# A change to a kernel

A Trainium2 kernel in Tile. Each change is traced through the code before it is run; then its result is given, and at the end why.

## The inputs

The reference program's inputs, by name, type and shape:

~~~text
x: float32 [2, 1024, 256]
cond_2048: float32 [2, 512]
cond_1024: float32 [2, 256]
mask_BxS_ik0: int32 [2, 1024]
mask_BxS_ff1: float32 [2, 1024]
L0_cond_ln_g: float32 [256]
L0_cond_ln_b: float32 [256]
L0_cond_ada_w: float32 [768, 512]
L0_cond_ada_b: float32 [768]
L0_cond_in_proj_w: float32 [1024, 256]
L0_cond_conv_w: float32 [512, 4]
L0_cond_conv_b: float32 [512]
L0_cond_x_proj_w: float32 [96, 512]
L0_cond_dt_proj_w: float32 [512, 64]
L0_cond_dt_proj_b: float32 [512]
L0_cond_A_log: float32 [512, 16]
L0_cond_D_param: float32 [512]
L0_cond_out_proj_w: float32 [256, 512]
L1_cond_norm1_g: float32 [256]
L1_cond_norm1_b: float32 [256]
L1_cond_norm2_g: float32 [256]
L1_cond_norm2_b: float32 [256]
L1_cond_Wx: float32 [512, 256]
L1_cond_bx: float32 [512]
L1_cond_Wz: float32 [512, 256]
L1_cond_bz: float32 [512]
L1_cond_Wf: float32 [256, 512]
L1_cond_bf: float32 [256]
L1_cond_Wada: float32 [768, 512]
L1_cond_bada: float32 [768]
L1_cond_Wc1: float32 [512, 512]
L1_cond_bc1: float32 [512]
L1_cond_Wc2: float32 [512, 512]
L1_cond_bc2: float32 [512]
L1_cond_Wdbc1: float32 [96, 512]
L1_cond_Wdt1: float32 [512, 64]
L1_cond_bdt1: float32 [512]
L1_cond_Alog1: float32 [512, 16]
L1_cond_Dp1: float32 [512]
L1_cond_Wdbc2: float32 [96, 512]
L1_cond_Wdt2: float32 [512, 64]
L1_cond_bdt2: float32 [512]
L1_cond_Alog2: float32 [512, 16]
L1_cond_Dp2: float32 [512]
L2_cond_norm_scale: float32 [256]
L2_cond_norm_bias: float32 [256]
L2_cond_Wq: float32 [256, 256]
L2_cond_bq: float32 [256]
L2_cond_Wk: float32 [256, 256]
L2_cond_bk: float32 [256]
L2_cond_Wv: float32 [256, 256]
L2_cond_bv: float32 [256]
L2_cond_film_emb_W: float32 [512, 512]
L2_cond_film_emb_b: float32 [512]
L2_cond_film_norm_scale: float32 [256]
L2_cond_film_norm_bias: float32 [256]
L2_cond_film_out_W: float32 [256, 256]
L2_cond_film_out_b: float32 [256]
L3_cond_norm_w: float32 [256]
L3_cond_norm_b: float32 [256]
L3_cond_q_w: float32 [256, 256]
L3_cond_q_b: float32 [256]
L3_cond_k_w: float32 [256, 256]
L3_cond_k_b: float32 [256]
L3_cond_v_w: float32 [256, 256]
L3_cond_v_b: float32 [256]
L3_cond_emb_w: float32 [512, 512]
L3_cond_emb_b: float32 [512]
L3_cond_sb_norm_w: float32 [256]
L3_cond_sb_norm_b: float32 [256]
L3_cond_out_w: float32 [256, 256]
L3_cond_out_b: float32 [256]
~~~

## The kernel

This version passes the check below. Parts that the changes do not touch are left out, as marked.

~~~python
from contextlib import ExitStack
import concourse.bass as bass
import concourse.tile as tile
from concourse import mybir
from concourse._compat import with_exitstack
from concourse.bass import ts
from concourse.bass_utils import run_bass_kernel_spmd
from concourse.masks import make_identity
F32 = mybir.dt.float32
I32 = mybir.dt.int32
AF = mybir.ActivationFunctionType
ALU = mybir.AluOpType
AX = mybir.AxisListType
B, T, D, DI, N, R = 2, 1024, 256, 512, 16, 64
H, DH = 16, 16
P = 128
NT = T // P
NS, DS = 4, 32
# ... lines 19 to 25 stand in the diff
for _name, _n in (
    ("ln_g0", 2), ("ln_b0", 2), ("ada_b0", 4), ("conv_w", 16), ("conv_b", 4),
    ("dt_b0", 4), ("D0", 4), ("Alog0", 64),
    ("n2g", 2), ("n2b", 2), ("bx", 4), ("bz", 4), ("bc1", 4), ("bc2", 4),
    ("dt_b1", 4), ("dt_b2", 4), ("D1", 4), ("D2", 4), ("Alog1", 64), ("Alog2", 64),
    ("ng2", 2), ("nb2", 2), ("bk2", 2), ("bv2", 2), ("emb_b2", 4), ("fg2", 2), ("fb2", 2),
    ("ng3", 2), ("nb3", 2), ("bq3", 4), ("bk3", 4), ("emb_b3", 4), ("fg3", 2), ("fb3", 2),
# ... lines 33 to 36 left out
_ROWS = {n: i for i, n in enumerate(("bf1", "bq2", "bo2", "bv3", "bo3"))}
@with_exitstack
def kernel_body(ctx: ExitStack, tc: tile.TileContext, a: dict, out: bass.AP):
    nc = tc.nc
    const = ctx.enter_context(tc.tile_pool(name="const", bufs=1))
    wp = ctx.enter_context(tc.tile_pool(name="wp", bufs=1))
    act = ctx.enter_context(tc.tile_pool(name="act", bufs=15))
    hbp = ctx.enter_context(tc.tile_pool(name="hbp", bufs=8))
    small = ctx.enter_context(tc.tile_pool(name="small", bufs=2))
    dram = ctx.enter_context(tc.tile_pool(name="dram", bufs=1, space=bass.MemoryType.DRAM))
    home = [act]
    def abuf(shape=(P, T), dtype=F32, pool=None):
        return (pool or home[0]).tile(list(shape), dtype, tag="act", name="act_t")
    psum = []
    def wide():
        return psum[-1].tile([P, T], F32, tag="dA", name="dA_t", bufs=2)
    def bank(tag=None):
# ... lines 54 to 60 stand in the diff
        return dram.tile(list(shape), F32, tag=name, name=name)
    work = [0]
    def mm(o, w, x, **kw):
        work[0] += x.shape[-1]
        nc.tensor.matmul(o, w, x, **kw)
# ... lines 66 to 71 stand in the diff
    nc.sync.dma_start(cT, a["condT"])
    mcol_i = const.tile([P, B * NT], I32, tag="mcol_i", name="mcol_i")
    nc.sync.dma_start(mcol_i, a["mask_i_cols"])
    ident = const.tile([P, P], F32, tag="ident", name="ident")
    make_identity(nc, ident)
# ... lines 77 to 84 left out
    blk3 = blk.rearrange("p (j i) -> p j i", i=DH)
    nc.gpsimd.affine_select(
        out=blk3, in_=blk3, compare_op=ALU.is_ge, fill=0.0, base=0,
        pattern=[[-DH, 8], [0, DH]], channel_multiplier=1,
# ... lines 89 to 94 left out
    nc.vector.tensor_reduce(fold, ident.rearrange("p (c n) -> p c n", n=NS), AX.X, ALU.add)
    keep = const.tile([P, B * NT], F32, tag="keep", name="keep")
    nc.vector.tensor_scalar(keep, mcol_i, 1.0, None, ALU.not_equal)
    def col(name, i=0, n=1):
        at, size = _COLS[name]
        assert i + n <= size
        return cols[:, at + i : at + i + n]
    def row(name):
        t = small.tile([P, D], F32, tag="row", name="row", bufs=1)
        nc.sync.dma_start(t, a["rows"][0, ts(_ROWS[name], D)].partition_broadcast(P))
        return t
    negA = []
    for i in range(3):
        t = const.tile([P, 64], F32, tag=f"negA{i}", name=f"negA{i}")
        nc.scalar.activation(t, col(f"Alog{i}", 0, 64), AF.Exp)
        nc.vector.tensor_scalar_mul(t, t, -1.0)
# ... lines 111 to 116 stand in the diff
        tiles = []
        for k in range(4):
            t = abuf((P, width))
            nc.sync.dma_start(t, a[name][ts(k, P), :width])
            tiles.append(t)
        return tiles
    def cond_cols(w, bias, n, aff):
        o = const.tile([P, n, B], F32, tag=f"cc_{bias}", name=f"cc_{bias}")
        ps = bank()
        for c in range(n):
            for k in range(4):
                mm(
                    ps[:, c * B : (c + 1) * B], w[k][:, ts(c, P)], sc[:, k, :],
# ... lines 130 to 132 left out
        nc.vector.tensor_tensor(
            o, ps[:, : n * B].rearrange("p (c b) -> p c b", b=B),
# ... lines 135 to 139 left out
        ps = bank()
# ... lines 141 to 162 left out
    cond = {"gate1": [], "s1": [], "o1": []}
    def cond_first():
        w = load_k("ada_w0", 2 * D)
        for _ in cond_cols(w, "ada_b0", 4, (2, 0, "ln_g0", "ln_b0", "aff0")):
# ... lines 167 to 181 left out
    def cond_later():
# ... lines 183 to 190 left out
        for b in range(B):
# ... lines 192 to 194 left out
            yield from cond_rows(w, scb, brow, 2 * D, b, f"gate1_{b}", cond["gate1"])
            o, s = made
            t = small_t((P, 2, D), "t2", 1)[:, 0, :]
            nc.gpsimd.tensor_scalar(s, s, 1.0, None, ALU.add)
            nc.gpsimd.tensor_tensor(t, s, g1[:, 1, :], ALU.mult)
            nc.gpsimd.tensor_tensor(o, o, t, ALU.add)
            nc.gpsimd.tensor_tensor(s, s, g1[:, 0, :], ALU.mult)
            cond["s1"].append(s)
            cond["o1"].append(o)
            yield
    def cond_last():
        for i in (2, 3):
            w = load_k(f"emb_w{i}", 2 * D)
            yield 4 * T
            yield from cond_cols(
# ... lines 210 to 227 stand in the diff
    def pipe(*pairs):
        last = None
        for make, use in pairs:
            if last is not None:
                last[0](last[1])
                if mode["part"]:
                    yield
            last = (use, make())
            yield
        last[0](last[1])
        yield
    def stats(src, mv):
        for j in range(4):
            st = small_t((P, 6), "st", 4)
            nc.vector.bn_stats(st, src[:, j, :])
            nc.vector.bn_aggr(mv[:, j, :], st)
    def root(mv):
        r = small_t((P, mv.shape[1]), "rstd", 4)
        nc.scalar.activation(r, mv[:, :, 1], AF.Ln, bias=eps)
        nc.scalar.activation(r, r, AF.Exp, scale=-0.5)
# ... lines 248 to 256 left out
    def scaled(src, r, q):
        o = abuf((P, 4, D))
        for j in range(4):
            nc.scalar.activation(
                o[:, j, :], src[:, j, :], AF.Identity,
                bias=q[:, j : j + 1], scale=r[:, j : j + 1],
# ... lines 263 to 276 left out
    def silu(t):
        nc.scalar.activation(t, t, AF.Silu)
        nc.scalar.preload_act_table_set("natural_log_exp_and_others")
    def channels(src, dst, func, scale, bias, halves=(0, 1)):
        def turn(i, c):
            ps = bank()
            for j in range(4):
                flip(ps[:, ts(j, P)], src[halves.index(i)][:, j, ts(c, P)])
            return ps
        def take(i, c, ps):
            nc.scalar.activation(
                dst[c][:, ts(i, 512)], ps, AF.Identity, bias=bias(c), scale=scale(c)
            )
        yield from pipe(*(
            (lambda i=i, c=c: turn(i, c), lambda ps, i=i, c=c: take(i, c, ps))
            for i in halves for c in range(2)
        ))
        if func is AF.Silu:
            done = slice(512 * halves[0], 512 * halves[-1] + 512)
# ... lines 296 to 303 stand in the diff
                ps, w[k // 2][:, k % 2, ts(m, P)], src[k][:, ts(ch, 512)],
                start=(k == 0), stop=(k == n - 1),
            )
        return ps
    def projected(w, src, func, bias, res, keep=True, to=None, count=None):
        def take(m, ch, ps):
            if ch == 0:
                res.append(abuf())
            kw = {} if bias is None else {"bias": bias(m)}
            nc.scalar.activation(res[-1][:, ts(ch, 512)], ps, AF.Identity, **kw)
        def leave(m):
# ... lines 315 to 325 stand in the diff
            take(m, 0, ps)
            ps = project(w, src, m, 1)
            yield
            take(m, 1, ps)
            if m < 3:
                ps = project(w, src, m + 1, 0)
            if func is AF.Silu:
# ... lines 333 to 335 left out
    def by_position(w, src, t2, bias=None):
        ps = bank().rearrange("p (t d) -> p t d", t=2)
        n = len(src)
        for i in range(2):
            for k in range(n):
                mm(
                    ps[:, i, :], src[k][:, ts(2 * t2 + i, P)], w[:, k, :],
                    start=(k == 0), stop=(bias is None and k == n - 1),
                )
            if bias is not None:
                mm(ps[:, i, :], ones, bias[0:1, :], start=False, stop=True)
        return ps
    def twice(v, n=2):
        return v.unsqueeze(1).to_broadcast([P, n, D])
    def diag(v, name=None, out=None):
        t = small_t((P, P), name) if out is None else out
        nc.scalar.activation(t, ident, AF.Identity, scale=v)
        return t
    def ssm_inputs(key, u, w_xp, w_dt, dt_b, st):
        dbl = abuf((R + 2 * N, T))
        def low(ch):
            ps = bank()
            for k in range(4):
                mm(
                    ps[: R + 2 * N, :], w_xp[:, k, :], u[k][:, ts(ch, 512)],
                    start=(k == 0), stop=(k == 3),
                )
# ... lines 363 to 373 stand in the diff
            mm(ps, w_dt[:, ts(d, P)], dbl[:R, ts(ch, 512)], start=True, stop=True)
            return ps
        def parts(d, ch, ps, dt, dtu):
            nc.scalar.activation(dt[:, ts(ch, 512)], ps, AF.Abs, bias=col(dt_b, d))
            nc.scalar.activation(dtu[:, ts(ch, 512)], ps, AF.Relu, bias=col(dt_b, d))
        ps = high(0, 0)
        yield
        for d in range(4):
            dt, dtu = abuf(), abuf()
            parts(d, 0, ps, dt, dtu)
            ps = high(d, 1)
            yield
            parts(d, 1, ps, dt, dtu)
            yield
            nc.scalar.activation(dt, dt, AF.Exp, scale=-1.0)
            nc.scalar.activation(dt, dt, AF.Ln, bias=one)
            if d < 3:
# ... lines 391 to 410 stand in the diff
            o, xn, AF.Identity, lambda c: s0[:, c, b : b + 1], lambda c: o0[:, c, b : b + 1]
        )
        w_xp, w_dt = weight("xp_w0", 4, R + 2 * N), weight64("dt_w0")
# ... lines 414 to 420 stand in the diff
            def conv(ch):
                ps = bank()
                for j in range(4):
                    lag = j if ch == 0 else 0
                    mm(
# ... lines 426 to 429 left out
            def shifted(ch, ps):
                nc.scalar.activation(t[:, ts(ch, 512)], ps, AF.Identity, bias=col("conv_b", m))
            yield from pipe(
                (lambda: project(w_in[:1], xn, m, 0), lambda ps: nc.scalar.copy(xin[:, :512], ps)),
                (lambda: project(w_in[:1], xn, m, 1), lambda ps: nc.scalar.copy(xin[:, 512:], ps)),
                (lambda: conv(0), lambda ps: shifted(0, ps)),
# ... lines 436 to 454 stand in the diff
                wz, mz, AF.Identity, lambda m: col(f"bc{i}", m), z, True, st["u"]
# ... lines 456 to 469 stand in the diff
                nc.vector.tensor_tensor(v, v, twice(cond["s1"][b], 4), ALU.mult)
                nc.gpsimd.tensor_tensor(v, v, twice(cond["o1"][b], 4), ALU.add)
                yield
            o = []
            yield from normed(skip, o)
# ... lines 475 to 481 stand in the diff
                o, xn, AF.Identity, lambda c: col("n2g", c), lambda c: col("n2b", c)
            )
            yield from projected(
                w_z, xn, AF.Identity, lambda m: col("bz", m), mz
            )
            wz1 = way(1)
            st2["g"] = dbuf((DI, T), f"g1{b}")
            yield from projected(
                w_x, xn, AF.Silu, lambda m: col("bx", m), [], False, st2["g"], st2["gates"]
            )
            wz2.append(way(2))
            yield from one_way(1, st1, wz1)
        def second():
# ... lines 495 to 519 stand in the diff
            self.soon = []
            self.credit = 0
        def add(self, *steps):
            self.queue.extend(steps)
        def first(self, steps, slots):
            self.soon.append([slots, steps])
        def step(self):
            while self.queue:
                at = work[0]
                try:
                    least = next(self.queue[0])
                    return max(work[0] - at, least or mode["least"])
                except StopIteration:
# ... lines 533 to 538 stand in the diff
                    self.soon.remove(v)
                    self.queue.insert(0, v[1])
            self.credit = min(self.credit + columns, 2 * T)
            while self.queue and self.credit > 0:
# ... lines 543 to 548 stand in the diff
                self.step()
    behind = Behind()
    class Scan:
        def __init__(self, key, nA, Dp, rev, gate, add=None):
            self.st = {"key": key, "have": [], "gates": []}
            self.nA, self.Dp, self.rev, self.gate, self.add = nA, Dp, rev, gate, add
            self.bc = [[None] * NK, [None] * NK]
            self.sp, self.ys, self.rest = {}, {}, {}
        def load_bc(self, k):
            for w in range(2):
                t = bcp.tile([P, T], F32, tag="bc", name="bc")
                at = w * N + k * NS
                nc.sync.dma_start(
                    t,
                    self.st["bc"][at : at + NS, :].unsqueeze(0).to_broadcast([DS, NS, T]),
                )
                self.bc[w][k] = t
# ... lines 566 to 583 left out
        def halves(self, dram_t, d, cp):
# ... lines 585 to 592 left out
        def decay(self, c, k):
            dA = wide()
            at = c * NK + k
# ... lines 596 to 601 left out
        def tile(self, c, k, dA, e):
            far = k % 2 == 1 and c % 2 == 0
# ... lines 604 to 625 left out
        def fold(self, d, cp, k, es):
            for ch in range(2):
                for j, e in enumerate(es):
                    at = 64 * ch + DS * j
                    nc.tensor.matmul(
                        self.ys[d, cp][at : at + DS, :], fold, e[:, ts(ch, 512)],
                        start=False, stop=(k == NK - 1),
                    )
        def finish(self, d, cp):
            t = yp.tile([P, 512], F32, tag="y", name="y")
            if self.gate:
                nc.vector.tensor_tensor(t, self.ys[d, cp], self.rest[d]["g"], ALU.mult)
            else:
                nc.scalar.copy(t, self.ys[d, cp])
# ... lines 640 to 647 stand in the diff
        ]
        made = {"decay": {}, "inputs": {}}
        def ahead(n, kind):
            if n < 2 * len(pairs):
                i, d, cp, k = pairs[n // 2]
                made[kind][n] = getattr(scans[i], kind)(4 * d + 2 * cp + n % 2, k)
        def fold(p):
            i, d, cp, k = pairs[p]
            if k == 0:
                scans[i].begin(d, cp)
            scans[i].fold(d, cp, k, [made["inputs"].pop(2 * p + j) for j in range(2)])
        def following(p):
            q = p - pairs[p][3] + NK
            if q < len(pairs):
                i, d, cp, _ = pairs[q]
                return scans[i], 4 * d + 2 * cp
        s = scans[0]
        behind.until(lambda: s.st["have"])
# ... lines 666 to 673 left out
        ahead(0, "decay")
        ahead(0, "inputs")
        ahead(1, "inputs")
        ahead(2, "inputs")
        for p, (i, d, cp, k) in enumerate(pairs):
# ... lines 679 to 684 stand in the diff
            if k == 2 and cp == 1:
                if d < 3:
                    s.load_rest(d + 1)
                elif nxt:
                    nxt[0].load_rest(0)
            ahead(2 * p + 3, "inputs")
            ahead(2 * p + 1, "decay")
            behind.slot(rates[i])
# ... lines 693 to 695 left out
            if ended and not scans[ended[0]].gate:
                scans[ended[0]].finish(*ended[1:])
            s.tile(4 * d + 2 * cp, k, made["decay"].pop(2 * p), made["inputs"][2 * p])
            if ended:
                if scans[ended[0]].gate:
                    scans[ended[0]].finish(*ended[1:])
                if ended[0] < i:
                    after[i - 1]()
            if k == 3:
                s.load_gate(d, cp)
# ... lines 706 to 709 left out
            if k == 1 and nxt:
                nxt[0].load_spread(nxt[1] + 1, 1)
            behind.slot(rates[i])
            s.tile(4 * d + 2 * cp + 1, k, made["decay"].pop(2 * p + 1), made["inputs"][2 * p + 1])
            if final and i + 1 < len(scans):
# ... lines 715 to 723 stand in the diff
        hT = [abuf() for _ in range(2)]
        yield from channels(
# ... lines 726 to 750 stand in the diff
        nc.vector.tensor_scalar(mneg, mneg_i, 1.0, NEG, ALU.is_equal, ALU.mult)
        kp = [abuf((P, 4, D)) for _ in range(2)]
        for c in range(2):
            kT = abuf()
            def masked(ch, ps):
                nc.vector.scalar_tensor_tensor(
                    kT[:, ts(ch, 512)], ps, col("bk2", c), mneg[:, ts(ch, 512)],
                    ALU.add, ALU.add,
                )
            yield from pipe(*(
                (lambda ch=ch: project(w_k, xn, c, ch), lambda ps, ch=ch: masked(ch, ps))
                for ch in range(2)
            ))
            mx = small_t((P, 1), "kmx")
            nc.vector.tensor_reduce(mx, kT, AX.X, ALU.max, negate=True)
            yield
            sm = small_t((P, 1), "ksm")
# ... lines 768 to 792 left out
        yield from pipe(*(
            (lambda t2=t2: by_position(w_vo[:, :, 0:D], xn, t2),
             lambda ps, t2=t2: kept(t2, ps))
# ... lines 796 to 800 left out
        for t2 in range(NT // 2):
# ... lines 802 to 826 left out
        at = small.tile([P, 2, P], F32, tag="at", name="at", bufs=1)
# ... lines 828 to 843 left out
        def outer(t2):
            ps = bank()
            for i in range(2):
                for c in range(2):
                    mm(
                        ps[:, ts(2 * i + c, P)], qT[c][:, ts(2 * t2 + i, P)], at[:, c, :],
# ... lines 850 to 852 left out
        def divided(t2, ps):
            nc.vector.tensor_tensor(
                y[t2 // 2][:, ts(t2 % 2, 2), :].rearrange("p t (h e) -> p (t h) e", e=DH),
                ps.rearrange("p (h e) -> p h e", e=DH),
                rq[:, ts(t2, 2), :].rearrange("p t h -> p (t h)").unsqueeze(2)
                .to_broadcast([P, 2 * H, DH]),
                ALU.mult,
            )
        yield from pipe(*(
            (lambda t2=t2: outer(t2), lambda ps, t2=t2: divided(t2, ps))
# ... lines 863 to 869 stand in the diff
        r_bv3 = row("bv3")
        vs = []
        def zeros():
            for _ in range(NT // 2):
                v = abuf((P, 2, H, 32))
# ... lines 875 to 881 stand in the diff
            nc.vector.tensor_tensor(ps, ps, twice(r_bv3), ALU.add)
            for i in range(2):
                nc.scalar.activation(
                    vs[t2][:, i, :, 0:DH], ps[:, i, :].rearrange("p (h e) -> p h e", e=DH),
                    AF.Identity, scale=col("mask3", b * NT + 2 * t2 + i),
                )
            st["v"].append(vs[t2])
        yield from pipe(*(
            (lambda t2=t2: by_position(w_v, xn, t2),
             lambda ps, t2=t2: masked(t2, ps))
            for t2 in range(NT // 2)
        ))
        nc.vector.tensor_scalar(mrow, mrow, 1.0, 1e6, ALU.subtract, ALU.mult)
        for g in range(4):
            qa, ka = [abuf(pool=act if b else None) for _ in range(2)]
            def put(o, ch, bias, ps):
                nc.scalar.activation(o[:, ts(ch, 512)], ps, AF.Identity, bias=bias)
            yield from pipe(
                *((lambda ch=ch: project(w_q, xn, g, ch),
                   lambda ps, ch=ch: put(qa, ch, col("bq3", g), ps)) for ch in range(2)),
# ... lines 902 to 909 stand in the diff
        y = [abuf((P, 4, D))]
        def turn(t):
            ps = bank()
            for g in range(4):
                flip(ps[:, ts(g, P)], st["y"][g][:, ts(t, P)])
            return ps
        def divide(t, ps):
            pv = ps.rearrange("p (h e) -> p h e", e=32)
            rs = small_t((P, H, 1), "rs")
            nc.vector.reciprocal(rs, pv[:, :, DH : DH + 1])
            nc.vector.tensor_tensor(
                y[0][:, t % 4, :].rearrange("p (h e) -> p h e", e=DH),
                pv[:, :, 0:DH], rs.to_broadcast([P, H, DH]), ALU.mult,
            )
        yield from pipe(*(
# ... lines 925 to 928 left out
    def attention(sts, done):
        groups = [(b, g) for b in range(B) for g in range(4)]
        mx, mh = {}, {}
        def qk(n):
# ... lines 933 to 935 left out
        def score(n, step, j, top):
            qa, ka = qk(n)
            r = slice(32 * j, 32 * j + 32)
            at, wide_at = divmod(step, 2) if top else divmod(step, NT)[::-1]
# ... lines 940 to 950 left out
        def maxima(n, half):
# ... lines 952 to 961 left out
            qa = qk(n)[0]
# ... lines 963 to 968 left out
        def sums(part, n, step, es):
# ... lines 970 to 973 left out
            for j in range(4):
                at = (j % 2) * 512 + part * 256
# ... lines 976 to 986 left out
        for n in range(-1, len(groups)):
# ... lines 988 to 990 left out
            for step in range(2 * NT):
# ... lines 992 to 998 left out
                for part in range(2):
# ... lines 1000 to 1018 left out
                    if late is not None:
                        sums(part, *late)
                        if part == 1 and late[0] % 4 == 3 and late[1] == NT - 1:
                            done(late[0] // 4, 0)
                        if part == 1:
                            late = None
                    behind.slot(rate)
                if has_e:
                    late = (n, step, es)
                if step == 2:
                    half1 = None
            if has_m:
                half1 = maxima(n + 1, 1)
            if n in (3, 7):
                for part in range(2):
                    sums(part, *late)
# ... lines 1035 to 1042 stand in the diff
    sts = [{"v": [], "qk": [], "y": []} for _ in range(B)]
    with ExitStack() as s:
        bcp, spread, fin, yp = [
            s.enter_context(tc.tile_pool(name=n, bufs=k))
            for n, k in (("bcp", 8), ("spread", 3), ("fin", 1), ("yp", 2))
        ]
        psum.append(s.enter_context(tc.tile_pool(name="psS", bufs=1, space=bass.MemoryType.PSUM)))
        s00 = Scan("00", negA[0], "D0", False, True)
        s01 = Scan("01", negA[0], "D0", False, True)
        s10 = Scan("10", negA[1], "D1", False, False)
        s20 = Scan("20", negA[2], "D2", True, True, s10)
# ... lines 1054 to 1109 stand in the diff
    f = {k: np.asarray(v) for k, v in i.items()}
    def cols(v):
        return v.reshape(-1, P).T
    def cols2(v):
        return v.reshape(-1, P, v.shape[1]).transpose(1, 0, 2).reshape(P, -1)
    def states(v):
        o = v.reshape(DI // DS, DS, NK, NS).transpose(1, 3, 0, 2)
        return o.reshape(P, -1)
    def heads(v, const_at=None):
        o = np.zeros((*v.shape[:-1], H, 32), v.dtype)
        o[..., :DH] = v.reshape(*v.shape[:-1], H, DH)
        if const_at is not None:
# ... lines 1122 to 1187 left out
~~~

## The check

Each version is built for the chip and then run in the instruction-level simulator with its race detector on. The run must end, and the outputs must be finite and agree with the reference within bounds. A version can fail by a data race, a semaphore race, a deadlock, NaN or inf, wrong values, a read of memory that it has not written, or a refusal by the build. The simulator fills memory that was never written with NaN and refuses most reads of bytes that still belong to an earlier tile. Tile gives a tile its slot at its first write; tiles of one tag take their slots in the order in which the code first writes them, while other ready work may be reordered; a deadlock over slots is found when the kernel is built.

## Change 1, to the kernel above

~~~diff
--- before.py
+++ after.py
@@ -19,7 +19,7 @@
 NK = N // NS
 EPS = 1e-5
 NEG = -1e30
-RATES = (1350, 1550, 1150, 1050, 1150, 1150)
+RATES = (1350, 1500, 1150, 1050, 1250, 1250)
 RATES3 = (640, 400)
 _COLS = {}
 _NCOLS = 0
@@ -54,7 +54,7 @@
         tag = tag or mode["bank"]
         return psum[-1].tile([P, 512], F32, tag=tag, name=f"{tag}_t", bufs=banks[tag])
     banks = {"bank": 2, "ys": 2, "av": 1, "sc": 6}
-    mode = {"bank": "bank", "part": False, "least": 640}
+    mode = {"bank": "bank", "part": False, "tail": False, "least": 640}
     def hb():
         return hbp.tile([P, T], F32, tag="hb", name="hb_t")
     def dbuf(shape, name):
@@ -66,6 +66,20 @@
     def flip(o, x):
         work[0] += P // 2
         nc.tensor.transpose(o, x, ident)
+    delayed = []
+    def later(slots, what):
+        if mode["tail"]:
+            what()
+        else:
+            delayed.append([slots, what])
+    def flush(slots=None):
+        for v in list(delayed):
+            v[0] -= 1
+            if slots is None or v[0] <= 0:
+                delayed.remove(v)
+                v[1]()
+    def save(slots, to, t):
+        later(slots, lambda: nc.sync.dma_start(to, t))
     cols = const.tile([P, _NCOLS], F32, tag="cols", name="cols")
     nc.sync.dma_start(cols, a["cols"])
     cT = const.tile([P, 4, B], F32, tag="cT", name="cT")
@@ -111,6 +125,7 @@
         negA.append(t)
     sc = const.tile([P, 4, B], F32, tag="sc", name="sc")
     nc.scalar.activation(sc, cT, AF.Silu)
+    nc.scalar.preload_act_table_set("natural_log_exp_and_others")
     def small_t(shape, tag, bufs=2):
         return small.tile(list(shape), F32, tag=tag, name=tag, bufs=bufs)
     def load_k(name, width):
@@ -210,18 +225,23 @@
                 w, f"emb_b{i}", 4, (0, 2, f"fg{i}", f"fb{i}", f"aff{i}")
             )
             yield
-    def weight(name, k, width, at=0, k0=0):
+    def weight(name, k, width, at=0, k0=0, slots=0, tag=None):
         t = wp.tile(
-            [P, k, width], F32, tag=f"w{k * width}", name=f"w_{name}",
-            bufs=4 if k * width == 1024 else 1,
+            [P, k, width], F32, tag=tag or f"w{k * width}", name=f"w_{name}",
+            bufs=4 if tag is None and k * width == 1024 else 1,
         )
-        nc.sync.dma_start(
-            t, a[name].rearrange("(k p) m -> p k m", p=P)[:, k0 : k0 + k, at : at + width]
-        )
+        src = a[name].rearrange("(k p) m -> p k m", p=P)[:, k0 : k0 + k, at : at + width]
+        if slots:
+            save(slots, t, src)
+        else:
+            nc.sync.dma_start(t, src)
         return t
-    def weight64(name):
+    def weight64(name, slots=0):
         t = wp.tile([R, DI], F32, tag="dt", name=f"w_{name}")
-        nc.sync.dma_start(t, a[name])
+        if slots:
+            save(slots, t, a[name])
+        else:
+            nc.sync.dma_start(t, a[name])
         return t
     def positions(src, i):
         return src[ts(i, 512), :].rearrange("(t p) d -> p t d", p=P)
@@ -296,8 +316,8 @@
             nc.scalar.activation(dst[0][:, done], dst[0][:, done], func)
             silu(dst[1][:, done])
             yield
-    def project(w, src, m, ch):
-        ps = bank()
+    def project(w, src, m, ch, ps=None):
+        ps = bank() if ps is None else ps
         n = len(src)
         for k in range(n):
             mm(
@@ -315,11 +335,11 @@
             if func is AF.Silu:
                 silu(res[-1])
             if to is not None:
-                nc.sync.dma_start(to[ts(m, P), :], res[-1])
+                save(2, to[ts(m, P), :], res[-1])
             if not keep:
                 res.pop()
             if count is not None:
-                count.append(m)
+                later(2, lambda: count.append(m))
         ps = project(w, src, 0, 0)
         yield
         for m in range(4):
@@ -363,11 +383,22 @@
             return ps
         def take(ch, ps):
             nc.scalar.copy(dbl[:, ts(ch, 512)], ps[: R + 2 * N, :])
-        yield from pipe(*(
-            (lambda ch=ch: low(ch), lambda ps, ch=ch: take(ch, ps)) for ch in range(2)
-        ))
+        if key == "00":
+            pss = [bank() for _ in range(2)]
+            for k in range(4):
+                for ch in range(2):
+                    mm(
+                        pss[ch][: R + 2 * N, :], w_xp[:, k, :], u[k][:, ts(ch, 512)],
+                        start=(k == 0), stop=(k == 3),
+                    )
+            for ch in range(2):
+                take(ch, pss[ch])
+        else:
+            yield from pipe(*(
+                (lambda ch=ch: low(ch), lambda ps, ch=ch: take(ch, ps)) for ch in range(2)
+            ))
         st["bc"] = dbuf((2 * N, T), f"bc_{key}")
-        nc.sync.dma_start(st["bc"], dbl[R : R + 2 * N, :])
+        save(2, st["bc"], dbl[R : R + 2 * N, :])
         st["dt"] = dbuf((2, DI, T), f"dt_{key}")
         def high(d, ch):
             ps = bank()
@@ -391,20 +422,23 @@
                 ps = high(d + 1, 0)
             yield
             nc.gpsimd.tensor_tensor(dt, dt, dtu, ALU.add)
-            nc.sync.dma_start(st["dt"][0, ts(d, P), :], dt)
+            save(3, st["dt"][0, ts(d, P), :], dt)
             if key != "00":
                 yield
             nc.gpsimd.tensor_tensor(dtu, dt, u[d], ALU.mult)
-            nc.sync.dma_start(st["dt"][1, ts(d, P), :], dtu)
-            st["have"].append(d)
+            save(3, st["dt"][1, ts(d, P), :], dtu)
+            later(3, lambda d=d: st["have"].append(d))
     def layer0(b, st):
         xt = [abuf((P, 4, D)) for _ in range(2)]
         for i in range(2):
             nc.sync.dma_start(xt[i], positions(a["x"][b], i))
-        w_in = [weight("in_w", 2, DI, i * DI) for i in range(2)]
+        if b:
+            w_in = [weight("in_w", 2, DI, i * DI) for i in range(2)]
         yield
         o = []
         yield from normed(xt, o)
+        if not b:
+            w_in = [weight("in_w", 2, DI, i * DI) for i in range(2)]
         xn = [abuf() for _ in range(2)]
         s0, o0 = cond["aff0"]
         yield from channels(
@@ -414,7 +448,25 @@
         u = []
         st["u"] = dbuf((DI, T), f"u0{b}")
         st["g"] = dbuf((DI, T), f"g0{b}")
-        for m in range(4):
+        for m in range(4 if b == 0 else 0):
+            ps, t = wide(), abuf()
+            for ch in range(2):
+                project(w_in[:1], xn, m, ch, ps[:, ts(ch, 512)])
+            nc.scalar.activation(
+                t, ps, AF.Identity, bias=col("conv_b", m), scale=col("conv_w", 4 * m + 3)
+            )
+            for j in range(1, 4):
+                nc.vector.scalar_tensor_tensor(
+                    t[:, j:], ps[:, : T - j], col("conv_w", 4 * m + 3 - j), t[:, j:],
+                    ALU.mult, ALU.add,
+                )
+            nc.scalar.activation(t, t, AF.Silu)
+            save(2, st["u"][ts(m, P), :], t)
+            u.append(t)
+            yield
+        if b == 0:
+            nc.scalar.preload_act_table_set("natural_log_exp_and_others")
+        for m in range(4 if b else 0):
             dgs = abuf((P, 4, P))
             dg = [diag(col("conv_w", 4 * m + j), out=dgs[:, j, :]) for j in range(4)]
             xin, t = abuf(), abuf()
@@ -436,19 +488,19 @@
                 (lambda: conv(1), lambda ps: shifted(1, ps)),
             )
             silu(t)
-            nc.sync.dma_start(st["u"][ts(m, P), :], t)
+            save(2, st["u"][ts(m, P), :], t)
             u.append(t)
         yield from ssm_inputs(f"0{b}", u, w_xp, w_dt, "dt_b0", st)
         yield from projected(
             w_in[1:], xn, AF.Silu, None, [], False, st["g"], st["gates"]
         )
-    def layer1(b, x0, st1, st2):
+    def layer1(b, st1, st2):
         mz = []
         xn = []
         def way(i):
             return [weight(f"c{i}_w", 2, DI, 0, k) for k in (0, 2)]
         def one_way(i, st, wz):
-            w_xp, w_dt = weight(f"xp_w{i}", 4, R + 2 * N), weight64(f"dt_w{i}")
+            w_xp, w_dt = weight(f"xp_w{i}", 4, R + 2 * N, slots=2), weight64(f"dt_w{i}", 2)
             st["u"] = dbuf((DI, T), f"u{i}{b}")
             z = []
             yield from projected(
@@ -456,14 +508,9 @@
             )
             yield from ssm_inputs(f"{i}{b}", z, w_xp, w_dt, f"dt_b{i}", st)
         def first():
-            while not written[b]:
-                yield 2 * T
-            xt = [abuf((P, 4, D)) for _ in range(2)]
-            for i in range(2):
-                nc.sync.dma_start(xt[i], positions(x0, i))
+            xt = yield from halves_of(x_of[1][b])
             w_z, w_x = [[weight("xz_w", 2, DI, at)] for at in (DI, 0)]
             st1["x"] = dbuf((T, D), f"x1{b}")
-            yield 4 * T
             skip = []
             yield from normed(xt, skip)
             for v in skip:
@@ -475,7 +522,7 @@
             for i, v in enumerate(skip):
                 nc.gpsimd.tensor_tensor(v, v, twice(cond["gate1"][b], 4), ALU.mult)
                 nc.gpsimd.tensor_tensor(xt[i], xt[i], v, ALU.add)
-                nc.sync.dma_start(positions(st1["x"], i), xt[i])
+                save(3, positions(st1["x"], i), xt[i])
                 yield
             xn.extend(abuf() for _ in range(2))
             yield from channels(
@@ -495,25 +542,25 @@
             yield from one_way(2, st2, wz2[0])
         wz2 = []
         return first(), second()
-    def residual(y, w, bias, src, dst, t2s=range(NT // 2)):
-        far = bias is not None and mode["part"]
-        def part(v, t2):
-            return v[ts(t2, 2 * P), :].rearrange("(t p) d -> p t d", p=P)
-        def make(t2):
-            xr = small_t((P, 2, D), "xr")
-            nc.sync.dma_start(xr, part(src, t2))
+    def load_src(src, bias, halves=(0, 1)):
+        far = bias is not None and mode["tail"]
+        xt = [abuf((P, 4, D)) for _ in halves]
+        for i, t in zip(halves, xt):
+            nc.sync.dma_start(t, positions(src, i))
             if far:
-                nc.gpsimd.tensor_tensor(xr, xr, twice(bias), ALU.add)
-            return xr, by_position(w, y, t2, None if far else bias)
-        def use(t2, v):
-            xr, ps = v
+                nc.gpsimd.tensor_tensor(t, t, twice(bias, 4), ALU.add)
+        return xt, None if far else bias
+    def residual(y, w, xt, bias, dst, t2s=range(NT // 2)):
+        def use(t2, ps):
+            xr = xt[(t2 - t2s[0]) // 2][:, ts(t2 % 2, 2), :]
             nc.vector.tensor_tensor(xr, xr, ps, ALU.add)
-            nc.sync.dma_start(part(dst, t2), xr)
+            save(2, dst[ts(t2, 2 * P), :].rearrange("(t p) d -> p t d", p=P), xr)
         return pipe(*(
-            (lambda t2=t2: make(t2), lambda v, t2=t2: use(t2, v)) for t2 in t2s
+            (lambda t2=t2: by_position(w, y, t2, bias), lambda ps, t2=t2: use(t2, ps))
+            for t2 in t2s
         ))
     x0 = [dbuf((T, D), f"x0{b}") for b in range(B)]
-    written, ready = [False] * B, [False] * B
+    x_of = {n: [[] for _ in range(B)] for n in (1, 2, 3)}
     class Behind:
         def __init__(self):
             self.queue = []
@@ -533,6 +580,7 @@
                     self.queue.pop(0)
             return 0
         def slot(self, columns):
+            flush(1)
             for v in list(self.soon):
                 v[0] -= 1
                 if v[0] <= 0:
@@ -543,6 +591,9 @@
                 self.credit -= self.step()
         def until(self, done):
             while not done():
+                if delayed:
+                    flush()
+                    continue
                 while self.soon:
                     self.queue.insert(0, self.soon.pop(0)[1])
                 assert self.queue
@@ -640,8 +691,8 @@
             if "y" not in self.st:
                 self.st["y"] = dbuf((DI, T), f"y_{self.st['key']}")
             for ch, dst in enumerate(self.halves(self.st["y"], d, cp)):
-                nc.sync.dma_start(dst, t[ts(ch, 64), :])
-    def chain(scans, rates, after):
+                save(1, dst, t[ts(ch, 64), :])
+    def chain(scans, rates, early, after):
         pairs = [
             (i, d, cp, k)
             for i in range(len(scans)) for d in range(4) for cp in range(2) for k in range(NK)
@@ -679,6 +730,8 @@
             s = scans[i]
             nxt = following(p)
             final = d == 3 and cp == 1
+            if d == 3 and cp == 0 and k == 0:
+                early[i]()
             if k == 0 and nxt:
                 for w in range(2):
                     nxt[0].load_spread(nxt[1], w)
@@ -715,9 +768,10 @@
                 scans[i + 1].load_bc(k)
         fold(len(pairs) - 1)
         scans[-1].finish(3, 1)
-        after[-1]()
+        flush()
     def stylize(b, y, aff, w_o, bias, src, dst, halves=(0, 1)):
         s, o = cond[aff]
+        xt, bias = load_src(src, bias, halves)
         yn = []
         yield from normed(y, yn)
         y.clear()
@@ -726,25 +780,31 @@
             yn, hT, AF.Silu, lambda c: s[:, c, b : b + 1], lambda c: o[:, c, b : b + 1], halves
         )
         yield from residual(
-            hT, w_o, bias, src, dst, range(2 * halves[0], 2 * halves[-1] + 2)
+            hT, w_o, xt, bias, dst, range(2 * halves[0], 2 * halves[-1] + 2)
         )
-    def normed_channels(src, g, bias, xn, then=lambda: None):
-        xb = [abuf((P, 4, D)) for _ in range(2)]
-        for i in range(2):
-            nc.sync.dma_start(xb[i], positions(src, i))
-        yield 4 * T
+    def hand_over(src, there):
+        def load():
+            xt = [abuf((P, 4, D)) for _ in range(2)]
+            for i in range(2):
+                nc.sync.dma_start(xt[i], positions(src, i))
+            there.extend(xt)
+        later(4, load)
+    def halves_of(there):
+        while not there:
+            yield 2 * T
+        return list(there)
+    def normed_channels(there, g, bias, xn, then=lambda: None):
+        xb = yield from halves_of(there)
         o = []
         yield from normed(xb, o)
         then()
         xn.extend(abuf() for _ in range(2))
         yield from channels(o, xn, AF.Identity, lambda c: col(g, c), lambda c: col(bias, c))
     def layer2(b, src, dst):
-        while not ready[b]:
-            yield 2 * T
         w_qk, w_vo = [weight("w2", 2, 2 * D, 2 * i * D) for i in range(2)]
         w_k = [w_qk[:, :, D:]]
         xn = []
-        yield from normed_channels(src, "ng2", "nb2", xn)
+        yield from normed_channels(x_of[2][b], "ng2", "nb2", xn)
         mneg_i, mneg = abuf((P, T), I32), abuf()
         nc.sync.dma_start(mneg_i, a["mask_i"][b].partition_broadcast(P))
         yield 2 * T
@@ -863,7 +923,8 @@
             for t2 in range(NT // 2)
         ))
         yield from stylize(b, y, "aff2", w_vo[:, :, D:], row("bo2"), src, dst)
-    def layer3(b, src, st):
+        hand_over(dst, x_of[3][b])
+    def layer3(b, st):
         xn = []
         w_q, w_k = [[weight("qk_w3", 2, DI, at)] for at in (0, DI)]
         w_v = weight("vo_w3", 2, D)
@@ -875,7 +936,7 @@
                 nc.gpsimd.memset(v, 0.0)
                 nc.gpsimd.memset(v[:, :, :, DH : DH + 1], 1.0)
                 vs.append(v)
-        yield from normed_channels(src, "ng3", "nb3", xn, zeros)
+        yield from normed_channels(x_of[3][b], "ng3", "nb3", xn, zeros)
         mrow = abuf((4, T))
         nc.sync.dma_start(mrow, a["mask_f"][b].partition_broadcast(4))
         def masked(t2, ps):
@@ -902,8 +963,8 @@
                 *((lambda ch=ch: project(w_k, xn, g, ch),
                    lambda ps, ch=ch: put(ka, ch, col("bk3", g), ps)) for ch in range(2)),
             )
-            nc.sync.dma_start(ka[DH + 1 :: 32, :], mrow)
-            st["qk"].append((qa, ka))
+            save(2, ka[DH + 1 :: 32, :], mrow)
+            later(2, lambda v=(qa, ka): st["qk"].append(v))
             yield
     def last(b, st, src, i):
         w_o = weight("vo_w3", 2, D, D)
@@ -1035,8 +1096,8 @@
                 late = None
                 done(n // 4, 1)
         mode.update(bank="sc", part=False)
-        while behind.queue:
-            behind.step()
+        while behind.queue or behind.soon:
+            behind.slot(2 * T)
     x2 = [dbuf((T, D), f"x2{b}") for b in range(B)]
     x3 = [dbuf((T, D), f"x3{b}") for b in range(B)]
     ctx.enter_context(tc.manual_schedule())
@@ -1054,56 +1115,64 @@
         s11 = Scan("11", negA[1], "D1", False, False)
         s21 = Scan("21", negA[2], "D2", True, True, s11)
         p00, p01 = layer0(0, s00.st), layer0(1, s01.st)
-        p10, p20 = layer1(0, x0[0], s10.st, s20.st)
-        p11, p21 = layer1(1, x0[1], s11.st, s21.st)
-        def gathered(st, w, gate):
-            y = [abuf() for _ in range(4)]
-            for d in range(4):
-                nc.sync.dma_start(y[d], st["y"][ts(d, P), :])
-            nc.gpsimd.tensor_tensor(w, w, twice(gate, 4), ALU.mult)
-            return y
-        def out0(b, st):
-            w = weight("out_w0", 4, D)
-            y = gathered(st, w, cond["gate0"][b])
-            def steps():
-                yield from residual(y, w, None, a["x"][b], x0[b])
-                written[b] = True
-            return steps()
-        def out1(b, st, x1):
-            w, bias = weight("f_w", 4, D), row("bf1")
-            y = gathered(st, w, cond["gate1"][b])
-            nc.gpsimd.tensor_tensor(bias, bias, cond["gate1"][b], ALU.mult)
-            def steps():
-                yield from residual(y, w, bias, x1, x2[b])
-                ready[b] = True
-            return steps()
+        p10, p20 = layer1(0, s10.st, s20.st)
+        p11, p21 = layer1(1, s11.st, s21.st)
+        class Closing:
+            def __init__(self, name, gate, b, st, src, dst, n, bias=None):
+                self.name, self.gate, self.b, self.st = name, gate, b, st
+                self.src, self.dst, self.n, self.bias = src, dst, n, bias
+            def early(self):
+                gate = cond[self.gate][self.b]
+                self.w = weight(self.name, 4, D, tag="wout")
+                self.row = self.bias and row(self.bias)
+                nc.gpsimd.tensor_tensor(self.w, self.w, twice(gate, 4), ALU.mult)
+                if self.bias:
+                    nc.gpsimd.tensor_tensor(self.row, self.row, gate, ALU.mult)
+            def after(self):
+                y = [abuf() for _ in range(4)]
+                res = []
+                def load():
+                    res.extend(load_src(self.src(), self.row))
+                    for d in range(4):
+                        nc.sync.dma_start(y[d], self.st["y"][ts(d, P), :])
+                def steps():
+                    while not res:
+                        yield 2 * T
+                    yield from residual(y, self.w, *res, self.dst)
+                    hand_over(self.dst, x_of[self.n][self.b])
+                later(3, load)
+                behind.first(steps(), 6)
+        outs = [
+            Closing("out_w0", "gate0", b, s0.st, lambda b=b: a["x"][b], x0[b], 1)
+            for b, s0 in enumerate((s00, s01))
+        ] + [
+            Closing("f_w", "gate1", b, s2.st, lambda s1=s1: s1.st["x"], x2[b], 2, "bf1")
+            for b, (s1, s2) in enumerate(((s10, s20), (s11, s21)))
+        ]
         behind.add(p00)
         for _ in range(7):
             behind.step()
         behind.add(
             cond_first(), p01, cond_later(), p10, p20, cond_last(), p11, p21,
-            layer2(0, x2[0], x3[0]), layer3(0, x3[0], sts[0]),
+            layer2(0, x2[0], x3[0]), layer3(0, sts[0]),
         )
         chain(
             [s00, s01, s10, s20, s11, s21],
             RATES,
-            [
-                lambda: behind.first(out0(0, s00.st), 3),
-                lambda: behind.first(out0(1, s01.st), 3),
-                lambda: None,
-                lambda: behind.first(out1(0, s20.st, s10.st["x"]), 3),
-                lambda: None,
-                lambda: None,
-            ],
+            *zip(*(
+                (o.early, o.after) if o else (lambda: None, lambda: None)
+                for o in (outs[0], outs[1], None, outs[2], None, outs[3])
+            )),
         )
         behind.until(lambda: len(sts[0]["qk"]) == 4)
     home[0] = ctx.enter_context(tc.tile_pool(name="act2", bufs=17))
     psum.append(ctx.enter_context(tc.tile_pool(name="psA", bufs=1, space=bass.MemoryType.PSUM)))
     banks["bank"] = 1
-    mode.update(part=True, least=320)
+    mode.update(part=True, tail=True, least=320)
+    outs[3].after()
     def done(b, half):
         behind.add(last(b, sts[b], x3[b], half))
-    behind.add(out1(1, s21.st, s11.st["x"]), layer2(1, x2[1], x3[1]), layer3(1, x3[1], sts[1]))
+    behind.add(layer2(1, x2[1], x3[1]), layer3(1, sts[1]))
     attention(sts, done)
 def _layout(i):
     import numpy as np
~~~

### Trace

1. Hunks in order.
- `RATES`: credit per slot, entries 1, 4 and 5.
- `mode["tail"]` is added.
- `later`, `flush`, `save`: sync DMAs become deferred closures.
- `preload_act_table_set` after the first `Silu`.
- `weight`/`weight64`: optional `slots` and `tag`.
- `project` takes an optional `ps`.
- `projected`: save and count deferred by 2.
- `ssm_inputs`: two banks at once for "00"; "bc" deferred 2, "dt" and `have` deferred 3.
- `layer0`: b=0 uses `wide()` (tag dA) and three Vector ops for the convolution.
- `layer1`: input comes from `x_of`; weights deferred 2.
- `load_src`/`residual`: two act tiles replace small tag "xr".
- `slot`/`until` flush.
- `finish` deferred 1; `chain` gains `early` and a final `flush()`.
- `stylize`, `hand_over`, `halves_of`, `normed_channels`, layers 2 and 3: tiles handed over through lists; "qk" deferred 2.
- `attention` drains with `slot`.
- `Closing` uses tag "wout" and calls `row` early.

2. Do the deferred closures capture the right values? `save` binds `to` and `t` per call, and `res[-1]` is evaluated before `res.pop()`. `lambda: count.append(m)` closes over `leave`'s own argument. `have` uses `d=d` and qk uses `v=(qa, ka)`. All are bound.

3. Can a flag precede its data? `count` is queued with 2 after a save with 2; `have` with 3 after both dt saves with 3. "bc" has 2 and is queued earlier still. `flush` walks a copy in list order, so at equal counts the save is emitted first. `until` flushes the whole list in order. A reader admitted by `have` is therefore emitted after the writes, and Tile then orders the DRAM tile's accesses.

4. The scan output: `save(1, dst, ...)` is queued in `finish`, and `after` then queues `load` with 3. The y saves leave at the next `slot`, two slots before `load` reads `st["y"]`. For the last scan, `flush()` follows `finish(3, 1)`, and `outs[3].after()` comes later with "tail" set, so `load` runs at once after the saves.

5. Hand-over: `residual` queues its last save with 2 and `hand_over` queues with 4, so x0, x2 and x3 are written in program order before being read. In `until`, list order gives the same. In the tail both are immediate. `while not res` and `while not there` yield 2T, and the next slot's `flush(1)` advances the load; `until` flushes before stepping. Neither loop can spin for ever.

6. Delayed weights: `w_xp` of `one_way` is first written 2 slots later. Its reader follows `projected`, eight projections of 4·512 = 2048 columns each. Credit is at most 2048 and grows by at most 1500 a slot, so one slot runs one or two such steps. Two slots pass long before `ssm_inputs`, and `until` flushes between steps. The write precedes the read.

7. New convolution at m=0: `ps` is [128,1024] F32, 4 KiB, two banks; each `project` writes its own 512 columns, hence its own bank, with `start` on k=0. Scalar reads both banks with scale `conv_w[4m+3]`. For j=1, Vector reads `ps[:, :1023]` and adds into `t[:, 1:]`; for j=3, `ps[:, :1021]` into `t[:, 3:]`. That gives weight 3−j to lag j, a causal filter. The Trainium skill forbids two PSUM tensor inputs to one Vector instruction; here one is PSUM and `t` is SBUF. The old pairing of `dg[j]` with lag is left out. Both in-place operands start at the same element.

8. "00" opens two `bank` tiles, with `bufs` 2. The groups sit in different banks, so per the skill's PSUM page the `first_mm` of one leaves the other's bits alone. No generator other than p00 runs yet, so no bank is held elsewhere.

9. Bank count when `Closing` preempts: `pipe` holds one made tile between yields, and a suspended generator holds one. Two in all, which fits.

10. Residual indices: for `halves=(1,)`, t2 is 2, 3; `(t2 - 2) // 2` is 0 and `ts(t2 % 2, 2)` covers positions 0–1 and 2–3. For both halves, t2=3 gives tile 1, positions 2–3. `res.extend` of (xt, None) gives two items, so `*res` matches. With "tail" the bias is added to xt by GpSimd in SBUF and None is passed on; otherwise it reaches the matmul.

11. Space: "wout" adds 4·256·4 = 4096 bytes per partition; "xr" was 2·256·4·2 = 4096 bytes and goes. The printed change is neutral.

12. Does "row", with `bufs=1`, deadlock? `early` of the second f_w writes bf1 at d=3, cp=0, k=0 of the last scan, and its last reader is `load_src` after the chain. If `layer3(0)` called `row("bv3")` after that, its sync load would wait on a reader itself behind later sync loads. Sixteen slots remain from there, about 20000 columns. The four q/k groups cost about 4·(4·1024 + 2·640) = 21500. So if layer 3 ends near the chain's end, its masked reads of bv3 lie just before `early`. The margin is narrow; the exact position needs left-out lines. If layer 3 were later still, this would be a cycle.

13. Act slots, 15. `Closing` now holds y 4 plus xt 2 = 6, formerly 4. Beside p21 projecting: mz 4 + z 4 + 6 = 14. Beside ssm steps: z 4 + dbl 1 + two dt/dtu pairs 4 + 6 = 15. Beside p10's ssm, where mz is still needed by p20: 4 + 4 + 1 + 2 + 6 = 17, and a load blocked on sync could stand before the dt saves that would free slots. Whether p10 is still there at that moment depends on the credit schedule: scan 1 gives 64·1500 = 96000 columns to the rest of cond_later, the first `Closing`'s residual and p10. The printed lines do not force the overlap.

14. Layer 3's last group: qa/ka 8 + vs 4 + xn 2 + mrow 1 = 15, which fits; the tail's `Closing` draws on act2.

15. Tail drain: `while behind.queue or behind.soon` calls `slot`, so the 6-slot countdown of the last `Closing` completes and layer 2 of b=1 gets its tiles.

16. Weighing: data order, indices and PSUM all close. The riskiest accesses are the early `row("bf1")` write and the six-tile `Closing` load; both would show as a slot deadlock at build. They hang on timing that the changed rates seem to place on the safe side, and no printed line forces either cycle. A pass is somewhat more likely, on the strength of the list-ordered `flush` and slot assignment at first write; deadlock is the main alternative.

Verdict before the run: it passes the check (chance of passing: 56 in 100).

### Result

The version passed the check.

## Why change 1 passed

A near version deadlocked:

~~~text
DeadlockException: Deadlock detected!
Tile w_out_w0_2369 (needed by I-2370, InstDMACopy from kernel.py::237) is waiting for a slot of tag 'w1024' of pool 'wp' (bufs=4); all of that tag's slots are held by w_c1_w_2227, w_c1_w_2229, w_c2_w_2355, w_c2_w_2357.
Tile dA_t_2438 (needed by I-2439, InstActivation from kernel.py::649) is waiting for a slot of tag 'dA' of pool 'psS' (bufs=2); all of that tag's slots are held by dA_t_2404, dA_t_2421.
If the tiles on a line above must be live at the same time, raise bufs= for their tag or give some of them another tag.
  line 1257, in kernel: with tile.TileContext(nc) as tc:
~~~

From that version to this one (the hunks that bear on the fault; 13 others are left out):

~~~diff
--- before.py
+++ after.py
@@ -226,8 +226,8 @@
             )
             yield
-    def weight(name, k, width, at=0, k0=0, slots=0):
+    def weight(name, k, width, at=0, k0=0, slots=0, tag=None):
         t = wp.tile(
-            [P, k, width], F32, tag=f"w{k * width}", name=f"w_{name}",
-            bufs=4 if k * width == 1024 else 1,
+            [P, k, width], F32, tag=tag or f"w{k * width}", name=f"w_{name}",
+            bufs=4 if tag is None and k * width == 1024 else 1,
         )
         src = a[name].rearrange("(k p) m -> p k m", p=P)[:, k0 : k0 + k, at : at + width]
@@ -1120,13 +1116,13 @@
         s21 = Scan("21", negA[2], "D2", True, True, s11)
         p00, p01 = layer0(0, s00.st), layer0(1, s01.st)
-        p10, p20 = layer1(0, x0[0], s10.st, s20.st)
-        p11, p21 = layer1(1, x0[1], s11.st, s21.st)
+        p10, p20 = layer1(0, s10.st, s20.st)
+        p11, p21 = layer1(1, s11.st, s21.st)
         class Closing:
-            def __init__(self, name, gate, b, st, src, dst, done, bias=None):
+            def __init__(self, name, gate, b, st, src, dst, n, bias=None):
                 self.name, self.gate, self.b, self.st = name, gate, b, st
-                self.src, self.dst, self.done, self.bias = src, dst, done, bias
+                self.src, self.dst, self.n, self.bias = src, dst, n, bias
             def early(self):
                 gate = cond[self.gate][self.b]
-                self.w = weight(self.name, 4, D)
+                self.w = weight(self.name, 4, D, tag="wout")
                 self.row = self.bias and row(self.bias)
                 nc.gpsimd.tensor_tensor(self.w, self.w, twice(gate, 4), ALU.mult)
~~~

The riskiest new thing is a weight load moved forward. `Closing.early` runs at `d == 3 and cp == 0 and k == 0`, while the generators behind the scan are still using weights. A `[P, 4, D]` weight is 4·256 = 1024 columns wide, so without another tag it falls under `w1024` (`bufs=4`).

`way(i)` takes two tiles of that tag. `first()` loads `way(1)` and then `way(2)` before `one_way(1, st1, wz1)`, which fills all four. The near message names exactly those holders, two `w_c1_w` and two `w_c2_w`, with `w_out_w0_2369` waiting. p10 starts only after the first output x0[0], so this is the second `out_w0`. The readers of `c1` come in the `one_way` that follows those loads, and the readers of `c2` only in p20, later in the code. Likely they cannot be reached while the load blocks its queue; the `dA` line is likely the scan stalled with it.

Here `weight(self.name, 4, D, tag="wout")` gives these weights their own slot, and `bufs=4 if tag is None` makes it one. One slot is enough: each earlier reader, the previous `residual`, is issued early in the next scan, before that scan's `early`. The earlier kernel loaded `out_w0` only after its scan, which is likely what protected it. That a tag's slots can all be held comes from the message, and that a slot is given at the first write from the check's text; that it is held until the last reader is inferred.

On a chip. No chip run of this version is shown, and a pass in the simulator leaves that open.

The trace in hindsight. Two steps err without harm. Step 6 says that a slot runs one or two of the 2048-column steps; `credit` is capped at `2 * T` = 2048, so one such step uses it up, and a slot runs at most one. Step 15 credits the drain at the end of `attention` with the 6-slot countdown of the last `Closing`; the `behind.slot(rate)` calls inside the loop of `attention` finish it long before. The verdict came from steps 12 to 16, but none tests the weight slots: step 11 quotes "wout" only for its 4096 bytes, never asking who holds `w1024`. So the real risk was not closed. Steps 3 to 6 rightly close the order of deferred saves, flags and weight loads, since the slip in step 6 only lengthens the wait before the reader. Step 12 (row, `bufs=1`) and step 13 (up to 17 act tiles against 15) stayed open, resting on left-out lines and on a guess about timing in step 16. The build's pass settles both for these rates only; no run at other rates is shown.

To carry over. When a load is moved ahead of the point where it used to run, list which tiles of its pool tag are still to be read at the new point and count them against `bufs`, not only the bytes.
